# A change to a kernel

A Trainium2 kernel in raw Bass. Each change is traced through the code before it is run; then its result is given, and at the end why.

## The inputs

From the reference program:

~~~python
kernel_name = 'mk_decoder_postln_d2_seqx_r8_e9dd71'
~~~

The reference program's inputs, by name, type and shape:

~~~text
x: float32 [4, 256, 256]
ctx_1024: float32 [4, 256, 128]
fside_BxSx2_0: float32 [4, 256, 2]
L0_attn_Wq: float32 [256, 1024]
L0_attn_Wk: float32 [256, 1024]
L0_attn_Wv: float32 [256, 2048]
L0_attn_Wg: float32 [256, 2048]
L0_attn_Ws: float32 [256, 1024]
L0_attn_Wo: float32 [2048, 256]
L0_attn_g_norm_weight: float32 [128]
L0_xattn_in_proj_w: float32 [256, 128]
L0_xattn_conv_w: float32 [256, 4]
L0_xattn_conv_b: float32 [256]
L0_xattn_x_proj_w: float32 [40, 256]
L0_xattn_dt_proj_w: float32 [256, 8]
L0_xattn_dt_proj_b: float32 [256]
L0_xattn_A_log: float32 [256, 16]
L0_xattn_D: float32 [256]
L0_ffn_w_router: float32 [64, 256]
L0_ffn_wg: float32 [64, 256, 176]
L0_ffn_wv: float32 [64, 256, 176]
L0_ffn_wo: float32 [64, 176, 256]
L0_ffn_swg: float32 [256, 176]
L0_ffn_swv: float32 [256, 176]
L0_ffn_swo: float32 [176, 256]
L1_attn_wq: float32 [256, 256]
L1_attn_bq: float32 [256]
L1_attn_wk: float32 [256, 256]
L1_attn_bk: float32 [256]
L1_attn_wv: float32 [256, 256]
L1_attn_bv: float32 [256]
L1_attn_wo: float32 [256, 256]
L1_attn_bo: float32 [256]
L1_xattn_Wq: float32 [256, 256]
L1_xattn_Wkv: float32 [128, 512]
L1_xattn_Wout: float32 [256, 256]
L1_xattn_bout: float32 [256]
L1_ffn_c_fc: float32 [256, 1024]
L1_ffn_c_proj: float32 [256, 1024]
~~~

## The kernel

This version passes the check below. Parts that the changes do not touch are left out, as marked.

~~~python
import itertools
from contextlib import ExitStack
import numpy as np
import concourse.bass as bass
from concourse import mybir
F32 = mybir.dt.float32
BF16 = mybir.dt.bfloat16
ALU = mybir.AluOpType
ACT = mybir.ActivationFunctionType
AX = mybir.AxisListType
P = 128
B, T, D = 4, 256, 256
TOK = B * T
# ... lines 14 to 21 left out
ET = DI // P
XD = DR + 2 * DS
E, TOPK, F = 64, 6, 176
FH = F // 2
FP = 96
SC = E + 2
NJ = 4
OVER = TOK * TOPK // P
NBLK = E + OVER
COLS = NBLK + NJ
FIXED = E // NJ
RING = 2
# ... lines 34 to 115 left out
def build(nc, a, out):
    with ExitStack() as ctx:
        mem = [ctx]
        def sb(name, shape, dt=F32):
            return mem[-1].enter_context(nc.sbuf_tensor(name, shape, dt))
        def sem(name):
            return ctx.enter_context(nc.semaphore(name))
        ps = ctx.enter_context(nc.psum_tensor("ps", [P, 8, 512], F32))
# ... lines 124 to 126 left out
        ident = sb("ident", [P, P])
# ... lines 128 to 159 left out
        on = sb("on", [P, TILES * 2, DV])
# ... lines 161 to 199 left out
        aux = drive[:, 0:ET]
        aux2 = drive[:, ET:2 * ET]
        mem.pop()
        attn_mem.close()
        x_wkv = sb("x_wkv", [P, 2 * D])
        x_wq = sb("x_wq", [P, KD, D])
        x_wo = sb("x_wo", [P, KD, D])
        x_bo = sb("x_bo", [P, D])
        ident_bf = sb("ident_bf", [P, P], BF16)
        head_sel = sb("head_sel", [P, P])
        pos = sb("pos", [P, TILES, 2])
        ang = sb("ang", [P, TILES, 2, 4])
        turns = sb("turns", [P, TILES, 2, 4])
        cos_sin = sb("cos_sin", [P, TILES, 2, 4])
        x_v = sb("x_v", [P, TILES, D])
        k_st = sb("k_st", [P, TILES, XH, SLOT], BF16)
        moe_mem = ExitStack()
        mem.append(moe_mem)
        key_f32 = sb("key_f32", [P, TILES, D])
        U32 = mybir.dt.uint32
        w_router = sb("w_router", [P, KD, E])
        iota = sb("iota", [P, P])
        tok_id = sb("tok_id", [P, TILES])
        tri_bf = sb("tri_bf", [P, P], BF16)
        ones_bf = sb("ones_bf", [P, P], BF16)
        top_logit = sb("top_logit", [P, TILES])
        score_sum = sb("score_sum", [P, TILES])
        score = sb("score", [P, TILES, SC])
        score_rest = sb("score_rest", [P, TILES, SC])
        top8 = sb("top8", [P, TILES, 8])
        chosen = sb("chosen", [P, TILES, E])
        chosen_bf = sb("chosen_bf", [P, TILES, E], BF16)
        blocks = sb("blocks", [P, E])
        blk_end = sb("blk_end", [P, E])
        blk_row = sb("blk_row", [P, E])
        place = sb("place", [P, TILES, E])
        place8 = sb("place8", [P, TILES, 8])
        slot = sb("slot", [P, TILES, TOPK])
        slot_blk = sb("slot_blk", [P, TILES, TOPK])
        slot_row = sb("slot_row", [P, TILES, TOPK])
        late = sb("late", [P, E])
        blk_expert = sb("blk_expert", [P, 1])
        expert_row = sb("expert_row", [1, P], mybir.dt.int32)
        groups_f = sb("groups_f", [1, 1])
        groups = sb("groups", [1, 2], mybir.dt.int32)
        tok_of = sb("tok_of", [P, COLS], U32)
        tok_cur = sb("tok_cur", [P, NJ], U32)
        tok_code = sb("tok_code", [P, TILES, TOPK])
        spare = sb("spare", [P, COLS])
        row_of = sb("row_of", [P, COLS], U32)
        row_cur = sb("row_cur", [P, NJ], U32)
        row_last = sb("row_last", [P, NJ], U32)
        pick = sb("pick", [P, TOPK, E])
        pick_w = sb("pick_w", [P, TILES, TOPK])
        blk_base = sb("blk_base", [P, E])
        far_base = sb("far_base", [P, E])
        over_gap = sb("over_gap", [P, E])
        hot_mem = ExitStack()
        mem.append(hot_mem)
        row_hot = sb("row_hot", [P, 2, TOPK, P])
        blk_hot = sb("blk_hot", [P, 2, TOPK, COLS])
        code_f, tok_f = blk_hot[:, 0, 0], blk_hot[:, 0, 1]
        prob = row_hot[:].rearrange("p a k n -> p (a k n)")[:, 0:TILES * E].rearrange("p (t e) -> p t e", t=TILES)
        mem.pop()
        hot_mem.close()
        key_rot = sb("key_rot", [P, 2, 2, P])
        key_part = sb("key_part", [P, 3, TILES, D], BF16)
        yg = key_part[:].rearrange("p a b c -> p (a b c)").bitcast(F32).rearrange("p (n d) -> p n d", d=CHUNK * D)
        l_wq = sb("l_wq", [P, KD, D])
        l_wkv = sb("l_wkv", [P, KD, 2 * D])
        l_wo = sb("l_wo", [P, KD, D])
        l_bq = sb("l_bq", [P, 2, KD])
        l_bkv = sb("l_bkv", [P, 2 * D])
        l_bo = sb("l_bo", [P, D])
        head_mask = sb("head_mask", [P, KVW])
        loop_mem = ExitStack()
        mem.append(loop_mem)
        w_gv = sb("w_gv", [P, RING * NJ, KD, 2 * F])
        w_dn = sb("w_dn", [FP, RING * NJ, 2, D])
        y_out = sb("y_out", [P, 2, NJ, D])
# ... lines 280 to 286 stand in the diff
        y_sh = sb("y_sh", [P, TILES, D])
        mem.pop()
        loop_mem.close()
        lqT = sb("lqT", [P, KD, TOK])
        lq_low = sb("lq_low", [P, KD, 512])
        lk = sb("lk", [P, TILES, D])
        lv = sb("lv", [P, TILES, D])
        kv = sb("kv", [P, B * KD, KVW])
        l_den = sb("l_den", [P, TILES, KD, LB])
        l_out = sb("l_out", [P, TILES, D])
        lk_low = l_out
        mem.pop()
        moe_mem.close()
        last_mem = ExitStack()
        mem.append(last_mem)
        rot = sb("rot", [P, 2, 2, 512])
        q_rot = sb("q_rot", [P, TILES, D])
        q_st = sb("q_st", [P, TILES, XH, SLOT], BF16)
        v_cols = sb("v_cols", [P, 2, 2, 4, QUAD])
        att_raw = sb("att_raw", [P, RAW, 256])
        part = sb("part", [P, 3, TILES, D], BF16)
        row_max = sb("row_max", [P, XPAIRS * 16])
        shift = sb("shift", [P, 2, 3, 32], BF16)
        shT = sb("shT", [32, 2, 3 * P], BF16)
        probT = sb("probT", [P, 8, 2, 2 * P])
        x_den = sb("x_den", [P, 2, 256])
        f_cols = sb("f_cols", [P, 3, 2])
        f_sum, f_scale, f_inv = (f_cols[:, n] for n in range(3))
        q_in = sb("q_in", [P, KD, HF], BF16)
        q_out = sb("q_out", [P, KH, D], BF16)
        qsT = k_st[:].rearrange("p a b c -> p (a b c)").rearrange("p (n t) -> p n t", n=XPAIRS)
        row_max4 = row_max[:].rearrange("p (u h m) -> p u h m", u=HALVES, h=2)
        f_in = rot[:].rearrange("p a b c -> p (a b c)").rearrange("p (k n) -> p k n", k=KD)
        f_out = q_rot
        hid_int = rot[:].rearrange("p a b c -> p (a b c)").rearrange("p (t d) -> p t d", d=D)
        x_part = part[:].rearrange("p a b c -> p a (b c)").rearrange("p a (k n) -> p a k n", k=KD)
        hid_f = q_rot[:].rearrange("p a b -> p (a b)").rearrange("p (a b) -> p a b", a=2)
        hid_r = q_st[:].rearrange("p a b c -> p (a b c)").bitcast(F32)[:, 0:2 * HF].rearrange("p (a b) -> p a b", a=2)
        hid_q = hid_int.rearrange("p a b -> p (a b)").bitcast(BF16).rearrange("p (a b) -> p a b", a=4)
        f_max = sb("f_max", [P, 4])
        f_rmax = sb("f_rmax", [P, 4])
        f_back = sb("f_back", [P, 4])
        ksT = sb("ksT", [P, XPAIRS, TOK], BF16)
        mem.pop()
        last_mem.close()
        x_dram = nc.dram_tensor("x_dram", (TOK, D), F32).ap()
        y_dram = nc.dram_tensor("y_dram", (RANKS * TOK + 2 * NJ * P, D), F32).ap()
        shift_dram = nc.dram_tensor("shift_dram", (HALVES, 3, 32 * P), BF16).ap()
        x_dbl_dram = nc.dram_tensor("x_dbl_dram", (XD, TOK), F32).ap()
        x_loaded = sem("x_loaded")
        const_loaded = sem("const_loaded")
        const_set = sem("const_set")
        qks_loaded = sem("qks_loaded")
        vg_loaded = sem("vg_loaded")
        wo_loaded = sem("wo_loaded")
        proj_ready = sem("proj_ready")
        qk_copied = sem("qk_copied")
        s_clipped = sem("s_clipped")
        eT_ready = sem("eT_ready")
        zT_ready = sem("zT_ready")
        lnz_ready = sem("lnz_ready")
        scores_ready = sem("scores_ready")
        scores_masked = sem("scores_masked")
        e_turned = sem("e_turned")
        e_copied = sem("e_copied")
        okT_ready = sem("okT_ready")
        ok_turned = sem("ok_turned")
        zi_ready = sem("zi_ready")
        slots_ready = sem("slots_ready")
        slots_shifted = sem("slots_shifted")
        slots_exp = sem("slots_exp")
        tanh_ready = sem("tanh_ready")
        gate_ready = sem("gate_ready")
        w_turned = sem("w_turned")
        wT_copied = sem("wT_copied")
        read_ready = sem("read_ready")
        read_masked = sem("read_masked")
        o_ready = sem("o_ready")
        squares_ready = sem("squares_ready")
        squares_read = sem("squares_read")
# ... lines 367 to 411 left out
        gathered = [sem(f"gathered{j}") for j in range(NJ)]
        w_loaded = [sem(f"w_loaded{j}") for j in range(NJ)]
        y_stored = [sem(f"y_stored{j}") for j in range(NJ)]
        wkv_loaded = sem("wkv_loaded")
        xg_turned = sem("xg_turned")
# ... lines 417 to 481 left out
        def used_groups(engine):
            engine.wait_ge(route_vec, 6)
            return engine.value_load(groups[0:1, 0:1], min_val=FIXED + 1, max_val=NBLK // NJ)
        @block.sync
        def _(sp):
# ... lines 487 to 493 left out
            for dst, src in ((ident, "ident"), (tri, "tri"), (gn_half, "gnorm")):
# ... lines 495 to 545 left out
            def load_block(e, j, gv, dn):
                sp.dma_start(gv, a["w_gv"][bass.ds(e, 1)].rearrange("a p k n -> (a p) k n")).then_inc(w_loaded[j], 16)
                sp.dma_start(dn, a["w_dn"][bass.ds(e, 1)].rearrange("a p k n -> (a p) k n")).then_inc(w_loaded[j], 16)
            for r in range(RING):
                for j in range(NJ):
                    if r:
                        sp.wait_ge(w_loaded[j], 32 * r)
                    load_block(r * NJ + j, j, w_gv[:, r * NJ + j], w_dn[:, r * NJ + j])
            sp.wait_ge(normed, 16)
            sp.dma_start(x_dram.rearrange("(t p) d -> p t d", p=P), xres[:]).then_inc(x_stored, 16)
# ... lines 556 to 561 left out
            with sp.Fori(0, FIXED // RING - 1) as d:
                for r in range(RING):
                    for j in range(NJ):
                        sp.wait_ge(down_copied, at(d * RING + r, NJ, j + 1) + TILES)
                        sp.sem_inc(load_due, 1)
                        sp.wait_ge(w_loaded[j], at(d, 32 * RING, 32 * (r + RING)))
                        sp.sem_inc(load_due, 1)
                        load_block(d * (RING * NJ) + ((r + RING) * NJ + j), j, w_gv[:, r * NJ + j], w_dn[:, r * NJ + j])
            sp.wait_ge(route_act, 3)
            used = used_groups(sp)
            with sp.Fori(FIXED, used) as i:
                for j in range(NJ):
                    e = sp.value_load(expert_row[0:1, bass.ds(i * NJ + (j - E), 1)], min_val=0, max_val=E - 1)
                    buf = bass.ds((i & 1) * NJ + j, 1)
                    sp.wait_ge(down_copied, at(i - RING, NJ, j + 1) + TILES)
# ... lines 577 to 579 left out
                    load_block(e, j, w_gv[:, buf].rearrange("p a k n -> p (a k) n"),
                               w_dn[:, buf].rearrange("p a k n -> p (a k) n"))
# ... lines 582 to 584 left out
            for j in range(NJ):
                sp.wait_ge(y_stored[j], at(used, 16, 0))
# ... lines 587 to 613 left out
        def _(pe):
# ... lines 615 to 661 left out
            def step(i, last_pair):
# ... lines 663 to 665 left out
                for n in range(2):
                    for t in range(4):
                        c = (4 * n + t) * P
                        last = nc.tensor.transpose(ps[:, X + n, t * P:(t + 1) * P], eT[:, c:c + P], ident[:])
# ... lines 670 to 701 left out
                for n in range(2):
                    for t in range(4):
                        c = (4 * n + t) * P
                        last = nc.tensor.transpose(ps[:, X + n, t * P:(t + 1) * P], okT[:, c:c + P], ident[:])
# ... lines 706 to 711 left out
                for n in range(2):
                    for t in range(4):
                        r = 4 * n + t
                        last = nc.tensor.transpose(ps[:, Y + n, t * P:(t + 1) * P],
                                                   slot_exp[:, 2 * r:2 * r + 2, :].rearrange("p a b -> p (a b)"), ident[:])
# ... lines 717 to 747 left out
                def turn(b):
# ... lines 749 to 751 left out
                    for h in range(2):
                        for t in range(2):
                            last = nc.tensor.transpose(ps[:, AB + b % 2, (2 * h + t) * P:(2 * h + t + 1) * P],
                                                       on[:, 2 * (2 * b + t) + h, :], ident[:])
# ... lines 756 to 787 left out
            for i in range(PAIRS):
                step(i, i == PAIRS - 1)
            pe.wait_ge(wkv_loaded, 16)
            pe.wait_ge(oT_copied, B * PAIRS)
            def project_keys(tiles):
                for t in tiles:
                    if t >= 4:
                        pe.wait_ge(xv_copied, t - 3)
                    mm(bank(t % 4), ctxT[:, t * P:(t + 1) * P], x_wkv[:], start=True, stop=True).then_inc(xproj_ready, 1)
            project_keys(range(TILES))
            def turn_x(n):
                for b in range(B):
                    pe.wait_ge(normed, 8 * n + 2 * b + 2)
                    for k in range(KD):
                        for t in range(2):
                            last = nc.tensor.transpose(ps[:, b, k * 256 + t * P:k * 256 + (t + 1) * P],
                                                       xres[:, 2 * b + t, k * P:(k + 1) * P], ident[:])
                    last.then_inc(x_turned, 1)
            for b in range(B):
                pe.wait_ge(y_gated, b + 1)
                for t in range(2):
                    mm(ps[:, X + b, t * 256:t * 256 + 256], ident[:], xres[:, 2 * b + t, :], start=True, stop=False)
                    for e in range(ET):
                        last = mm(ps[:, X + b, t * 256 + e * P:t * 256 + (e + 1) * P], v[:, 2 * b + e, t * P:(t + 1) * P],
                                  ident[:], start=False, stop=(e == ET - 1))
                last.then_inc(y_turned, 1)
            pe.wait_ge(xv_copied, TILES)
            turn_x(1)
            pe.wait_ge(moe_consts, 96)
            for t in range(TILES):
                if t % 2 == 0:
                    pe.wait_ge(xT_copied, t // 2 + 1)
                for k in range(KD):
                    last = mm(ps[:, X, t * E:(t + 1) * E], xT[:, k, t * P:(t + 1) * P], w_router[:, k, :],
                              start=(k == 0), stop=(k == KD - 1))
            last.then_inc(route_mm, 1)
            def gate_up(j, x_of, w):
                for k in range(KD):
                    last = mm(ps[:, j, 0:2 * F], x_of(k), w(k), start=(k == 0), stop=(k == KD - 1))
                last.then_inc(gv_ready, 1)
            def turn_hid(n, j, bk):
                pe.wait_ge(hid_ready, n + 1)
                for f in range(2):
                    last = nc.tensor.transpose(ps[0:FH, bk, f * P:(f + 1) * P], hid[:, j, f * FH:(f + 1) * FH], ident[:])
                last.then_inc(hid_turned, 1)
            def down(n, j, bk, w):
                pe.wait_ge(hidT_copied, n + 1)
                for f in range(2):
                    last = mm(ps[:, bk, 256:512], hidT[:, j, f * P:(f + 1) * P], w(f), start=(f == 0), stop=(f == 1))
                last.then_inc(down_ready, 1)
            def shared_up(tiles):
                for t in tiles:
                    if t >= NJ:
                        pe.wait_ge(down_copied, t - NJ + 1)
                    gate_up(t % NJ, lambda k: xT[:, k, t * P:(t + 1) * P], lambda k: sh_gv[:, k, :])
            def shared_down(tiles):
                for t in tiles:
                    turn_hid(t, t % NJ, t % NJ)
                for t in tiles:
                    down(t, t % NJ, t % NJ, lambda f: sh_dn[:, f, :])
            pe.wait_ge(layer_loaded, 128)
            shared_up(range(NJ))
            pe.wait_ge(route_vec, 2)
            pe.wait_ge(pool_set, 6)
            for t in range(TILES):
                for q in range(t + 1):
                    last = mm(ps[:, X + 1, t * E:(t + 1) * E], ones_bf[:] if q < t else tri_bf[:], chosen_bf[:, q, :],
                              start=(q == 0), stop=(q == t))
            for t in range(TILES):
                last = mm(ps[:, Y, 0:E], ones_bf[:], chosen_bf[:, t, :], start=(t == 0), stop=(t == TILES - 1))
            last.then_inc(route_mm, 1)
            shared_down(range(NJ))
            shared_up(range(NJ, TILES))
            for n in range(TILES * TOPK):
                t, k = n // TOPK, n % TOPK
                pe.wait_ge(hot_scaled, n + 1)
                last = mm(ps[:, Y + 1, 0:COLS], row_hot[:, t % 2, k, :], blk_hot[:, t % 2, k, :], start=(n == 0),
                          stop=(n == TILES * TOPK - 1))
                if k == TOPK - 1:
                    last.then_inc(hot_used, 1)
# ... lines 868 to 879 stand in the diff
                    pe.wait_ge(down_copied, at(i, NJ, j + 1) + TILES - NJ)
                    gate_up(2 * j + 1, lambda k: xgT[:, j, k * P:(k + 1) * P], lambda k: gv(j, k))
                def turn_up(j):
                    turn_hid(i * NJ + (j + TILES), j, 2 * j + 1)
                for j in range(NJ):
                    up_g(j)
                    if j >= 2:
# ... lines 887 to 905 stand in the diff
            pe.wait_ge(down_copied, at(used, NJ, 0) + TILES)
            pe.wait_ge(xgT_copied, at(used, NJ, NJ))
            def turn_key(n, bk):
                for t in range(TILES):
                    last = nc.tensor.transpose(bank(bk).bitcast(BF16)[:, t * P:(t + 1) * P],
                                               k_st[:, t, 2 * n:2 * n + 2, :].rearrange("p a b -> p (a b)"), ident_bf[:])
                last.then_inc(heads_turned, 1)
            pe.wait_ge(stacked, 6)
            for n in range(EARLY_KEYS):
                if n >= 8 and n % 2 == 0:
                    pe.wait_ge(ksT_copied, (n - 8) // 2 + 1)
                elif n >= 8:
                    pe.wait_ge(keys_moved, (n - 9) // 2 + 1)
                turn_key(n, n % 8)
            pe.wait_ge(ksT_copied, EARLY_KEYS // 2)
            pe.wait_ge(keys_moved, EARLY_KEYS // 2)
            def turn_added(b):
                pe.wait_ge(normed, 16 + 2 * b + 2)
                if b:
                    pe.wait_ge(xT_copied, 4 * TURN["x2"] + b)
                for k in range(KD):
                    for t in range(2):
                        last = nc.tensor.transpose(ps[:, 0, k * 256 + t * P:k * 256 + (t + 1) * P],
                                                   xres[:, 2 * b + t, k * P:(k + 1) * P], ident[:])
                last.then_inc(x_turned, 1)
            def project_q(b):
                c = slice((b % 2) * 256, (b % 2) * 256 + 256)
                for m in range(KD):
                    for k in range(KD):
                        last = mm(ps[:, 4 + 2 * m + b // 2, c], l_wq[:, k, m * P:(m + 1) * P],
                                  xT[:, k, b * 256:(b + 1) * 256], start=(k == 0), stop=(k == KD - 1))
                    last.then_inc(lproj_ready, 1)
            def project_kv(t):
                pe.wait_ge(xT_copied, 4 * TURN["x2"] + t // 2 + 1)
                if t >= 2:
                    pe.wait_ge(lkv_added, 2 * (t - 2) + 2)
                for k in range(KD):
                    last = mm(bank(1 + t % 2), xT[:, k, t * P:(t + 1) * P], l_wkv[:, k, :], start=(k == 0), stop=(k == KD - 1))
                last.then_inc(lproj_ready, 1)
            def keys_values(b):
                pe.wait_ge(k_done, 2 * b + 2)
                if b:
                    pe.wait_ge(kv_masked, LINEAR_VEC["kv", b - 1])
                for m in range(KD):
                    c, o = slice(m * P, (m + 1) * P), 256 * m
                    for t in range(2):
                        mm(ps[:, 3, o:o + P], lk[:, 2 * b + t, c], lv[:, 2 * b + t, c], start=(t == 0), stop=(t == 1))
                    for t in range(2):
                        last = mm(ps[:, 3, o + P:o + KVW], lk[:, 2 * b + t, c], ones[:, 0:LB], start=(t == 0), stop=(t == 1))
                last.then_inc(kv_ready, 1)
            def read_state(t):
                b = t // 2
                pe.wait_ge(elu_done, 2 * b + 2)
                pe.wait_ge(kv_masked, LINEAR_VEC["kv", b])
                if t < 2:
                    pe.wait_ge(elu_split, 8)
                elif t < 4:
                    pe.wait_ge(kv_masked, LINEAR_VEC["read", t - 2])
                elif t > 4:
                    pe.wait_ge(kv_masked, LINEAR_VEC["read", t - 3])
                for m in range(KD):
                    last = mm(ps[:, READ_BANK[t], m * KVW:(m + 1) * KVW], lqT[:, m, t * P:(t + 1) * P], kv[:, KD * b + m, :],
                              start=True, stop=True)
                last.then_inc(kv_ready, 1)
            def turn_batch(src, b, bk):
                for k in range(KD):
                    for t in range(2):
                        last = nc.tensor.transpose(ps[:, bk, k * 256 + t * P:k * 256 + (t + 1) * P],
                                                   src[:, 2 * b + t, k * P:(k + 1) * P], ident[:])
                last.then_inc(x_turned, 1)
            def turn_read(b):
                pe.wait_ge(kv_masked, LINEAR_VEC["read", 2 * b + 1])
                if b < 2:
                    pe.wait_ge(elu_split, 16)
                else:
                    pe.wait_ge(xT_copied, 4 * TURN["att0"] + b - 1)
                turn_batch(l_out, b, 5 + 2 * (b % 2))
            def mix_read(b):
                pe.wait_ge(xT_copied, 4 * TURN["att0"] + b + 1)
                for t in (2 * b, 2 * b + 1):
# ... lines 986 to 1160 left out
            def turn_last(b):
                pe.wait_ge(normed, 32 + 2 * b + 2)
                for k in range(KD):
                    for t in range(2):
                        last = nc.tensor.transpose(ps[:, 4 + b, k * 256 + t * P:k * 256 + (t + 1) * P],
                                                   xres[:, 2 * b + t, k * P:(k + 1) * P], ident[:])
# ... lines 1167 to 1201 left out
                              start=(k == 0), stop=(k == KH - 1))
                if half != 0:
                    last.then_inc(f_out_ready, 1)
            turn_last(0)
            pe.wait_ge(unit_free, len(UNITS))
            project_att(1, x_wo, range(4, TILES))
            turn_last(1)
            pe.wait_ge(ternary, 4)
            up(0)
            turn_last(2)
            up(1)
            turn_last(3)
            for t in range(TILES - 1):
                turn_h(t)
                if t + 2 < TILES:
                    up(t + 2)
                down_f(t)
            for half in range(2):
                turn_h(TILES - 1, half)
            for half in range(2):
                down_f(TILES - 1, half)
        @block.gpsimd
        def _(pool):
            nc.gpsimd.memset(x_pad[:, :, :, 0:DC - 1], 0.0).then_inc(pool_set, 1)
            G = nc.gpsimd
            pool.wait_ge(scan_consts, 48)
            for e in range(ET):
                pool.wait_ge(u_ready, e + 1)
                G.tensor_scalar(y[:, e], u[:, e], s_cols[:, e, DC + 2:DC + 3], None, ALU.mult).then_inc(pool_set, 1)
            pool.wait_ge(pool_set, 3)
            def drive_of(m):
                n, e = m // 2, m % 2
                pool.wait_ge(b_loaded[n % 2], 16 * (n // 2 + 1))
                if m >= LEADS:
                    pool.wait_ge(scanned, m - LEADS + 1)
                G.tensor_tensor(drive_buf(m), du[:, e], b_row[:, n % 2], ALU.mult).then_inc(drive_ready, 1)
            def read_of(m, last_scan):
                n, e = m // 2, m % 2
                pool.wait_ge(c_loaded[n % 2], 16 * (n // 2 + 1))
                pool.wait_ge(scanned, last_scan + 1)
                G.tensor_tensor(state_of(m), state_of(m), c_row[:, n % 2], ALU.mult).then_inc(read_out, 1)
                pool.wait_ge(read_out, m + 1)
                if m >= 2:
                    pool.wait_ge(y_added, m - 1)
                G.tensor_tensor(y[:, e], y[:, e], state_of(m), ALU.add).then_inc(y_added, 1)
            def read_and_drive(reads, drives, behind):
                for k in range(max(len(reads), len(drives))):
                    for m in reads[k:k + 1]:
                        read_of(m, max(m, *behind))
                    for m in drives[k:k + 1]:
                        drive_of(m)
            for e in range(ET):
                pool.wait_ge(softplus_step, 4 + 2 * e)
                G.tensor_tensor(du[:, e], delta[:, e], u[:, e], ALU.mult).then_inc(pool_set, 1)
            pool.wait_ge(pool_set, 3 + ET)
            for i in range(1, PAIRS):
                read_and_drive(early_reads(i), early_drives(i), (0, *units_at((i, "front"))))
                read_and_drive(units_at((i, "masks")), units_at((i + 1, "front")), (0, *units_at((i, "masks2"))))
                if i < PAIRS - 1:
                    pool.wait_ge(zT_ready, i + 2)
                read_and_drive(units_at((i, "masks2")), [], (0, 0))
            read_and_drive(early_reads(PAIRS), [], (0, 0))
            pool.wait_ge(y_turned, 4)
            G.memset(ones_bf[:], 1.0).then_inc(pool_set, 1)
            G.memset(k_st[:, :, :, SHIFT:SHIFT + 3], 1.0).then_inc(pool_set, 1)
            G.memset(k_st[:, :, :, SHIFT + 3:SLOT], 0.0).then_inc(pool_set, 1)
            pool.wait_ge(layer_loaded, 128)
            pi = float(np.pi)
            for half, freq in enumerate((1.0, 0.01)):
                for n in range(2):
                    out = ang[:, :, n, half::2]
                    G.tensor_scalar(out, pos[:], freq, (0.5 * pi, 0.0)[n], ALU.mult, ALU.add).then_inc(angle, 1)
            pool.wait_ge(angle, 4)
            G.tensor_scalar(turns[:], ang[:], 0.5 / pi, ROUND, ALU.mult, ALU.add).then_inc(angle, 1)
            pool.wait_ge(angle, 5)
            G.tensor_scalar(turns[:], turns[:], -ROUND, -2.0 * pi, ALU.add, ALU.mult).then_inc(angle, 1)
            pool.wait_ge(angle, 6)
            G.tensor_tensor(ang[:], ang[:], turns[:], ALU.add).then_inc(angle, 1)
            pool.wait_ge(angle, 7)
            in_pi = 3.1415925
# ... lines 1282 to 1299 stand in the diff
                        pool.wait_ge(down_copied, NJ * (i - 1) + j + 1 + TILES)
                        scatter(i % 2, j, row_of[:, NJ * (i - 1) + j:NJ * (i - 1) + j + 1])
            used = used_groups(pool)
            with pool.Fori(FIXED, used) as i:
                for j in range(NJ):
                    pool.wait_ge(gathered[j], at(i, 16, 16))
                    pool.sem_inc(gather_due, 1)
                    pool.wait_ge(y_stored[j], at(i, 16, -16))
                    pool.sem_inc(gather_due, 1)
                G.tensor_copy(tok_cur[:], tok_of[:, bass.ds(i * NJ + NJ, NJ)]).then_inc(tok_picked, 1)
                pool.wait_ge(tok_picked, at(i, 1, 1 - FIXED))
                pool.sem_inc(gather_due, 1)
                G.tensor_copy(row_cur[:], row_of[:, bass.ds(i * NJ - NJ, NJ)]).then_inc(row_picked, 1)
                pool.wait_ge(row_picked, at(i, 1, 1 - FIXED))
                for j in range(NJ):
# ... lines 1315 to 1321 stand in the diff
            G.tensor_copy(row_last[:], row_of[:, bass.ds(used * NJ - NJ, NJ)]).then_inc(last_picked, 1)
            pool.wait_ge(last_picked, 1)
            for j in range(NJ):
                pool.wait_ge(down_copied, at(used, NJ, j + 1 - NJ + TILES))
                pool.sem_inc(gather_due, 1)
                scatter(0, j, row_last[:, j:j + 1])
            def add_bias(bias):
                for b in range(B):
                    r = xres[:, 2 * b:2 * b + 2, :]
                    G.tensor_tensor(r, r, bias[:].unsqueeze(1).to_broadcast([P, 2, D]), ALU.add).then_inc(bias_added, 1)
            pool.wait_ge(x_turned, 4 * TURN["x2"] + 4)
            pool.wait_ge(elu_done, 8)
            add_bias(l_bo)
            G.memset(q_st[:, 0:6, :, SHIFT:SLOT], 0.0).then_inc(pool_set, 1)
            pool.wait_ge(bias_added, B)
            pool.wait_ge(attended, TILES)
            G.memset(v_cols[:], 0.0).then_inc(pool_set, 1)
            G.memset(q_st[:, 6:8, :, SHIFT:SLOT], 0.0).then_inc(pool_set, 1)
            pool.wait_ge(pool_set, 11)
            for s in range(2):
                den = QUAD // 2 + XD_H * s
                G.memset(v_cols[:, s, :, :, den:den + XD_H], 1.0).then_inc(pool_set, 1)
            pool.wait_ge(x_turned, 4 * TURN["x3"] + 4)
            pool.wait_ge(stacked, 14)
            add_bias(x_bo)
            pool.wait_ge(xv_copied, TILES)
            pool.wait_ge(pool_set, 13)
            def place_v(s):
                b, half, first = s % STEPS // 2, s % 2, s // STEPS * (GH * XD_H) + 4 * XD_H * (s % 2)
                pool.wait_ge(pv_ready, s + 1)
                G.tensor_copy(v_cols[:, half, :, :, XD_H * half:XD_H * (half + 1)],
                              x_v[:, 2 * b:2 * b + 2, first:first + 4 * XD_H].rearrange("p t (h d) -> p t h d", h=4)
                              ).then_inc(v_placed, 1)
            def split_shift(u):
                c, parts, n = slice(32 * u, 32 * (u + 1)), shift[:, u % 2], 5 * u
                pool.wait_ge(unit_free, UNIT["rows", 8 * u + 7] + 1)
                if u >= 2:
                    pool.wait_ge(unit_ready, UNIT["shift", u - 2] + 1)
                G.tensor_scalar(parts[:, 0], row_max[:, c], -1.0, None, ALU.mult).then_inc(shift_split, 1)
                pool.wait_ge(shift_split, n + 1)
                G.tensor_tensor(row_max[:, c], row_max[:, c], parts[:, 0], ALU.add).then_inc(shift_split, 1)
                pool.wait_ge(shift_split, n + 2)
                G.tensor_scalar(parts[:, 1], row_max[:, c], -1.0, None, ALU.mult).then_inc(shift_split, 1)
                pool.wait_ge(shift_split, n + 3)
                G.tensor_tensor(row_max[:, c], row_max[:, c], parts[:, 1], ALU.add).then_inc(shift_split, 1)
                pool.wait_ge(shift_split, n + 4)
                G.tensor_scalar(parts[:, 2], row_max[:, c], -1.0, None, ALU.mult).then_inc(shift_split, 1)
            for s in range(XGROUPS * STEPS):
                place_v(s)
                if s == 1:
                    split_shift(0)
                    split_shift(1)
                elif s >= 4 and s % 4 == 0 and s // 4 + 1 < HALVES:
                    split_shift(s // 4 + 1)
            def back_of(t):
                c = slice(t % 4, t % 4 + 1)
                pool.wait_ge(h_max, 2 * t + 2)
                G.tensor_scalar(f_back[:, c], f_max[:, c], f_scale[:, 1:2], 1.0 / 255, ALU.mult,
                                ALU.mult).then_inc(out_normed, 1)
            def norm_out(t):
                pool.wait_ge(ln_scale, 2 * (14 + t) + 2)
                G.tensor_scalar(xres[:, t, :], xres[:, t, :], moments[:, t, 0:1], ln_rstd[:, t:t + 1], ALU.subtract,
                                ALU.mult).then_inc(out_normed, 1)
            for t in range(TILES):
                back_of(t)
                if t >= 2:
                    norm_out(t - 2)
            norm_out(TILES - 2)
        @block.scalar
        def _(act):
            def f(out, in_, func, **kw):
                return nc.scalar.activation(out, in_, func, **kw)
            def copy_qk(i, pieces):
                for n in pieces:
                    act.wait_ge(proj_ready, at(i, 14, n + 1))
                    dst = (qT, kT)[n // 2]
                    f(dst[:, (n % 2) * 512:(n % 2) * 512 + 512], bank(PJ + n % 2), ACT.Copy).then_inc(qk_copied, 1)
            def exp_slots(i):
                for n in range(2):
                    act.wait_ge(s_clipped, at(i, 2, n + 1))
# ... lines 1402 to 1568 left out
            def hidT_of(n, j, bk):
                act.wait_ge(hid_turned, n + 1)
                f(hidT[:, j, :], ps[0:FH, bk, 0:2 * P], ACT.Copy).then_inc(hidT_copied, 1)
# ... lines 1572 to 1595 left out
            def xgT_of(i, j, first):
                act.wait_ge(xg_turned, at(i, NJ, j + 1))
# ... lines 1598 to 1600 left out
            def group(i, side=None):
                for j in range(NJ):
                    g_tanh_of(i * NJ + (j + TILES), j, 2 * j + 1)
                    if side and j == 1:
                        side(0)
                    if j >= 2:
                        hidT_of(i * NJ + (j - 2 + TILES), j - 2, 2 * (j - 2) + 1)
                for j in range(NJ):
                    if j + 2 < NJ:
                        hidT_of(i * NJ + (j + 2 + TILES), j + 2, 2 * (j + 2) + 1)
                    xgT_of(i + 1, j, False)
                    if side and j:
                        side(j)
# ... lines 1614 to 1632 left out
            for i in range(FIXED):
                if i in (8, 10, 12):
                    group(i, lambda q: cast_key(i // 2 - 4, q))
                elif i > 12:
                    group(i, lambda q: stack_key(i - 10, q))
                else:
                    group(i)
            with act.Fori(FIXED, used_groups(act)) as i:
                group(i)
# ... lines 1642 to 1823 left out
        def _(dve):
# ... lines 1825 to 2048 left out
            def per_tile(col, n):
                return col.unsqueeze(2).to_broadcast([P, TILES, n])
# ... lines 2051 to 2110 left out
            V.tensor_scalar(tok_of[:], tok_f, -ROUND, None, ALU.add).then_inc(route_vec, 1)
# ... lines 2112 to 2116 left out
            V.tensor_scalar(groups[:, 0:1], groups_f[:], float(FIXED), None, ALU.add).then_inc(route_vec, 1)
# ... lines 2118 to 2153 left out
            def group(i, half=None, side=None):
                for j in range(NJ):
                    hidden(i * NJ + (j + TILES), j, 2 * j + 1)
                for j in range(NJ):
                    if side:
                        side(j)
                    dve.wait_ge(down_ready, i * NJ + (j + TILES + 1))
                    if half is None:
                        dve.wait_ge(y_stored[j], at(i, 16, 0))
                    elif i > 1:
                        dve.wait_ge(y_stored[j], at(i, 16, -16))
                    V.tensor_scalar(y_out[:, half or 0, j, :], ps[:, 2 * j + 1, 256:512], 0.5, None, ALU.mult).then_inc(down_copied, 1)
# ... lines 2166 to 2188 left out
            for i in range(TILES):
                group(i, (i + 1) % 2)
                rotate_key(i)
            for i in range(TILES, FIXED):
                group(i, (i + 1) % 2, lambda q: side_work(i, q))
            with dve.Fori(FIXED, used_groups(dve)) as i:
                group(i)
# ... lines 2196 to 2460 left out
def host_layout(inp):
# ... lines 2462 to 2468 left out
    col = {n: g["L0_xattn_" + n].reshape(ET, P, -1) for n in ("conv_w", "conv_b", "dt_proj_b", "D", "A_log")}
    out = dict(
# ... lines 2471 to 2474 left out
        ident=np.eye(P, dtype=np.float32), tri=np.concatenate([t, np.ones((P, P), np.float32), t], 1),
        ctxT=g["ctx_1024"].reshape(TOK, CTX).T, w_in=g["L0_xattn_in_proj_w"].T, xp_w=kp(g["L0_xattn_x_proj_w"].T),
        dt_w=g["L0_xattn_dt_proj_w"].T,
        s_cols=np.concatenate([col[n] for n in ("conv_w", "conv_b", "dt_proj_b", "D")], 2).transpose(1, 0, 2),
        a_log=col["A_log"].transpose(1, 0, 2),
    )
    def ffn(gate, value, down):
        lead = gate.shape[:-2]
        gv = np.concatenate([gate, value], -1).reshape(*lead, KD, P, 2 * F)
        return np.moveaxis(gv, -3, -2), np.moveaxis(down.reshape(*lead, 2, FH, D), -3, -2)
    out["w_router"] = kp(g["L0_ffn_w_router"].T)
    out["w_gv"], rows = ffn(g["L0_ffn_wg"], g["L0_ffn_wv"], g["L0_ffn_wo"])
    out["w_dn"] = np.concatenate([rows, np.zeros((E, FP - FH, 2, D), np.float32)], 1)
# ... lines 2488 to 2503 left out
    for quad, half, s, d in itertools.product(range(4), range(2), range(2), range(XD_H)):
# ... lines 2505 to 2522 left out
~~~

## The check

Each version is built for the chip and then run in the instruction-level simulator with its race detector on. The run must end, and the outputs must be finite and agree with the reference within bounds. A version can fail by a data race, a semaphore race, a deadlock, NaN or inf, wrong values, a read of memory that it has not written, or a refusal by the build. The simulator fills memory that was never written with NaN and refuses most reads of bytes that still belong to an earlier tile. The race detector takes semaphore waits and drains, with what follows from them, as order. Queue order serves between TensorE's matmuls and transposes, except in the row-tile case below; on another engine it does not order a compute instruction's write after an earlier compute instruction's read, whatever the distance. It also counts as data races, when nothing orders them, two engines on one PSUM bank and 32-partition quadrant, reads included; two matmuls from different row tiles of one tiling mode into one bank and quadrant; and two Pool instructions in which different Q7 cores both read or both write the same 16 partitions, the cores being counted from each operand's start partition. A wait on an engine's compute instruction covers its earlier compute instructions. Most reads of SBUF or PSUM bytes last written under another tensor's name are refused, padding included.

## Change 1, to the kernel above

~~~diff
--- before.py
+++ after.py
@@ -280,7 +280,7 @@
         g_th = sb("g_th", [P, NJ, F])
         hid = sb("hid", [P, NJ, F])
         hidT = sb("hidT", [FH, NJ, 2 * P])
-        xg = sb("xg", [P, NJ, D])
+        xg = sb("xg", [P, 2, NJ, D])
         xgT = sb("xgT", [P, NJ, KD * P])
         sh_gv = sb("sh_gv", [P, KD, 2 * F])
         sh_dn = sb("sh_dn", [FH, 2, D])
@@ -868,12 +868,12 @@
             pe.wait_ge(route_vec, 4)
             nc.tensor.transpose(ps[0:1, Y, 0:P], blk_expert[:], ident[:]).then_inc(route_mm, 1)
             shared_down(range(NJ, TILES))
-            def turn_g(i, j):
+            def turn_g(i, j, half):
                 pe.wait_ge(gathered[j], at(i, 16, 16))
                 for k in range(KD):
-                    last = nc.tensor.transpose(ps[:, 2 * j, k * P:(k + 1) * P], xg[:, j, k * P:(k + 1) * P], ident[:])
+                    last = nc.tensor.transpose(ps[:, 2 * j, k * P:(k + 1) * P], xg[:, half, j, k * P:(k + 1) * P], ident[:])
                 last.then_inc(xg_turned, 1)
-            def group(i, gv, dn):
+            def group(i, half, gv, dn):
                 def up_g(j):
                     pe.wait_ge(xgT_copied, at(i, NJ, j + 1))
                     pe.wait_ge(w_loaded[j], at(i, 32, 32))
@@ -887,19 +887,19 @@
                         turn_up(j - 2)
                 for j in range(NJ):
                     down(i * NJ + (j + TILES), j, 2 * j + 1, lambda f: dn(j, f))
-                    turn_g(i + 1, j)
+                    turn_g(i + 1, j, half)
                     if j + 2 < NJ:
                         turn_up(j + 2)
             pe.wait_ge(down_copied, TILES)
             pe.wait_ge(route_act, 3)
             for j in range(NJ):
-                turn_g(0, j)
+                turn_g(0, j, 0)
             with pe.Fori(0, FIXED // RING) as d:
                 for r in range(RING):
-                    group(d * RING + r, lambda j, k: w_gv[:, r * NJ + j, k, :], lambda j, f: w_dn[0:FH, r * NJ + j, f, :])
+                    group(d * RING + r, (r + 1) % 2, lambda j, k: w_gv[:, r * NJ + j, k, :], lambda j, f: w_dn[0:FH, r * NJ + j, f, :])
             used = used_groups(pe)
             with pe.Fori(FIXED, used) as i:
-                group(i, lambda j, k: w_gv[:, bass.ds((i & 1) * NJ + j, 1), k, :].rearrange("p a n -> p (a n)"),
+                group(i, 0, lambda j, k: w_gv[:, bass.ds((i & 1) * NJ + j, 1), k, :].rearrange("p a n -> p (a n)"),
                       lambda j, f: w_dn[0:FH, bass.ds((i & 1) * NJ + j, 1), f, :].rearrange("p a n -> p (a n)"))
             def copy_x_wait(n):
                 pe.wait_ge(xT_copied, 4 * TURN[f"x{n}"] + 4)
@@ -1282,18 +1282,23 @@
             G.tensor_scalar(ang[:], ang[:], in_pi, -in_pi, ALU.min, ALU.max).then_inc(angle, 1)
             pool.wait_ge(route_vec, 5)
             pool.wait_ge(x_stored, 16)
-            def gather(j, col):
-                G.indirect_dma_start(xg[:, j, :], None, x_dram, bass.IndirectOffsetOnAxis(ap=col, axis=0)
+            def gather(half, j, col):
+                G.indirect_dma_start(xg[:, half, j, :], None, x_dram, bass.IndirectOffsetOnAxis(ap=col, axis=0)
                                      ).then_inc(gathered[j], 16)
             def scatter(half, j, col):
                 G.indirect_dma_start(y_dram, bass.IndirectOffsetOnAxis(ap=col, axis=0), y_out[:, half, j, :], None
                                      ).then_inc(y_stored[j], 16)
-            for j in range(NJ):
-                gather(j, tok_of[:, j:j + 1])
+            for i in range(2):
+                for j in range(NJ):
+                    if i:
+                        pool.wait_ge(gathered[j], 16)
+                    gather(i, j, tok_of[:, NJ * i + j:NJ * i + j + 1])
             for i in range(FIXED):
                 for j in range(NJ):
-                    pool.wait_ge(xg_turned, NJ * i + j + 1)
-                    gather(j, tok_of[:, NJ * (i + 1) + j:NJ * (i + 1) + j + 1])
+                    if i < FIXED - 1:
+                        pool.wait_ge(xg_turned, NJ * i + j + 1)
+                        pool.wait_ge(gathered[j], 16 * (i + 2))
+                        gather(i % 2, j, tok_of[:, NJ * (i + 2) + j:NJ * (i + 2) + j + 1])
                     if i == 1 and j == 0:
                         pool.wait_ge(rows_placed, 1)
                     if i:
@@ -1315,7 +1320,7 @@
                     pool.sem_inc(gather_due, 1)
                     pool.wait_ge(xg_turned, at(i, NJ, j + 1))
                     pool.sem_inc(gather_due, 1)
-                    gather(j, tok_cur[:, j:j + 1])
+                    gather(0, j, tok_cur[:, j:j + 1])
                     pool.wait_ge(down_copied, at(i, NJ, j + 1 - NJ + TILES))
                     pool.sem_inc(gather_due, 1)
                     scatter(0, j, row_cur[:, j:j + 1])
~~~

### Trace

1. The hunks in the diff's order.
   - `xg` becomes `[P, 2, NJ, D]`: 8192 bytes per partition instead of 4096. `xgT`, `sh_gv`, `sh_dn` and `y_sh` are allocated after it.
   - PE `turn_g` takes a `half` and reads `xg[:, half, j, ...]`; the bank stays `2 * j`, and `gathered[j]` and `xg_turned` are the semaphores. `group` takes `half` too.
   - The PE calls: `turn_g(0, j, 0)`, the fixed loop with `(r + 1) % 2`, the dynamic loop with 0.
   - Pool: `gather` takes a half, two groups are gathered in advance, the fixed loop gathers group `i + 2` with an added wait on `gathered[j]`, and its last trip gathers nothing.
   - The dynamic Pool loop gathers into half 0.

2. Constants: E = 64, NJ = 4, so FIXED = 16; RING = 2; OVER = 1024*6/128 = 48, NBLK = 112, COLS = 116. From its uses, `at(i, a, b)` is a*i + b. The largest column in the fixed gathers is 4*(14+2)+3 = 67, below 116. The waits on `route_vec` 5 and `x_stored` 16 still precede all gathers, so `tok_of` and `x_dram` are covered as before.

3. Does each group sit in the half PE reads? The prologue puts group 0 in half 0 and group 1 in half 1.
   - Pool trip 0 puts group 2 in half 0, trip 1 group 3 in half 1, trip 7 group 9 in half 1, trip 14 group 16 in half 0. Trip 15 skips the gather.
   - PE: `turn_g(0, j, 0)` reads group 0. Group 0 (r = 0) turns group 1 from half 1; group 1 (r = 1) turns group 2 from half 0; group 8 turns 9 from half 1; group 15 (r = 1) turns 16 from half 0.
   - Dynamic trip 16 gathers group 17 into half 0, and PE `group(16, 0, ...)` turns group 17 from half 0. The parity agrees everywhere, including the handover at 16.

4. Can a gather overwrite rows PE still reads? Trip i writes half i%2, last holding group i, after `pool.wait_ge(xg_turned, NJ * i + j + 1)`.
   - The count for group g, block j is 4g+j+1: trip 0, j = 0 waits 1, the first turn; trip 14, j = 3 waits 60, the turn of group 14.
   - The increment is on the last transpose of that block. TensorE matmuls complete in program order, so both halves of the row are read.
   - Dynamic trip 16 waits 4*16+j+1 = 65 to 68, the turns of group 16 in half 0. The write-after-read closes in every trip.

5. Can `gathered[j]` be met by a mixture? The Trainium skill warns that two DMAs in flight on one semaphore let a wait for a multiple of 16 pass before the earlier transfer has landed.
   - Prologue: group 1 is issued after `pool.wait_ge(gathered[j], 16)`, so group 0 has landed.
   - Trip 0: group 2 is issued after 32, groups 0 and 1 landed. Trip 7: after 144, groups 0 to 8. Trip 14: after 256, groups 0 to 15.
   - Thus one gather per semaphore is in flight. PE waits 16 for group 0, 32 for group 1, 272 for group 16, each reached only when that group is complete. A value already one step higher still satisfies a `wait_ge` rightly. The same run-ahead stands in the `w_loaded` prologue, with a wait on `32 * r` before the next load.

6. Does the count meet the dynamic loop? The fixed part issues 17 gathers per j: 2 in the prologue and 15 in trips 0 to 14. That totals 272. Pool trip 16 waits `at(i, 16, 16)` = 272, so it is met exactly. It then issues group 17, raising the total to 288, which PE group 16 awaits for `turn_g(17)`. The last trip, i = used-1, gathers group `used`, and PE turns it. The totals match the old ones.

7. Can a cycle form? Pool trip i waits for the turn of group i, done by PE in group i-1, whose own wait on `gathered[j]` needs gather i, issued two trips earlier.
   - The added wait on 16*(i+2) needs gather i+1, issued one trip earlier and depending on no later engine work.
   - The scatter then waits for `down_copied` of group i-1. PE group i-1 needs gather i, already issued, and does not need the scatter in front of it.
   - On trip 15 the scatter of group 14 needs `down_copied` 4*14+j+1+8, produced by DVE group 14, whose `y_stored` wait is 16*13, met by scatters 0 to 12, all issued by then. No cycle appears.

8. The skipped last trip also drops `xg_turned` 61 to 64. Does a scatter depend on it? `scatter(1, j, ...)` for group 14 reads `y_out` half 1, written by DVE group 14 with `(14 + 1) % 2` = 1; `down_copied` guards it. The DVE write of group 14 itself followed scatters 0 to 12 through `y_stored`. The turn waits guarded the gathers into `xg`, and on trip 15 no `xg` write happens. The `rows_placed` wait at i = 1, j = 0 stays outside the new `if`, so it is kept before the first scatter.

9. Are the operands legal? `xg[:, half, j, :]` is a `[128, 256]` slice with contiguous fp32 rows; partitions come from dim 0. `half` is a Python integer everywhere, even in the dynamic loops, so no new register-held offset arises. PE output banks 0, 2, 4, 6 and their xgT waits in `up_g` are unchanged. Every byte read from half 0 or 1 was written by a gather under the name `xg`.

10. Could the extra 4096 bytes upset neighbours? `loop_mem` starts with `w_gv` 8*2*352*4 = 22528, `w_dn` 16384 and `y_out` 8192, so 47104 bytes lie ahead of `g_th`.
    - `xg` follows `g_th`, `hid` and `hidT`, so those keep their places; `xgT`, `sh_gv`, `sh_dn`, `y_sh` move up by 4096.
    - `lqT` onward reuse the base of `loop_mem`: 8192+4096+8192+8192 plus `kv`, `l_den` and an 8192 `l_out`. The definitions of KVW and LB are left out.
    - Half 1 is last read in PE group 15 and half 0 in the final turn, before the following parts' `xgT_copied` wait.
    - `sh_gv` and `sh_dn` are loaded by lines left out, and attention tensors may lie under their new places. The total space cannot be formed, since many base tensors are left out. No printed line shows a conflict.

11. Weighing: the riskiest new access is the gather of group i+2 into half i%2 while group i+1 is pending. It is closed by the pair `pool.wait_ge(xg_turned, NJ * i + j + 1)` and `pool.wait_ge(gathered[j], 16 * (i + 2))`. The remaining doubt is the shifted addresses and the unformed space total. The forecast is that the version passes.

Verdict before the run: it passes the check (chance of passing: 77 in 100).

### Result

The version failed with a semaphore race.

~~~text
SemaphoreRace: DVE (I-9630) waits for semaphore $186 y_stored0 >= 16, which can be met by Pool (I-5441) (incremented it to 16) and also by Pool (I-5477) (incremented it to 32): on hardware the wait may pass after either.
~~~

## Trying a fix

The message names DVE's wait for `y_stored0` >= 16 and two Pool increments. In the fixed part only group 2 has that value: `at(i, 16, -16)` at i = 2. The scatter in Pool trip 1 (group 0) raises the count to 16, the one in trip 2 (group 1) to 32. Before the second scatter Pool waits for `down_copied` 13, DVE group 1, and for turns and gathers; none proves the first scatter complete or DVE's wait passed. `gather(i % 2, ...)` set it off: group 2 is now gathered in trip 0, ahead of the first scatter, so DVE can reach its wait sooner; the trip 1 gathers likely masked the gap. The repair must order each scatter after the previous one on its semaphore. Waiting in Pool covers all fixed trips and keeps both halves in use; the dynamic loop already has such a wait.

~~~diff
--- before.py
+++ after.py
@@ -1303,4 +1303,6 @@
                         pool.wait_ge(rows_placed, 1)
                     if i:
+                        if i > 1:
+                            pool.wait_ge(y_stored[j], 16 * (i - 1))
                         pool.wait_ge(down_copied, NJ * (i - 1) + j + 1 + TILES)
                         scatter(i % 2, j, row_of[:, NJ * (i - 1) + j:NJ * (i - 1) + j + 1])
~~~

Trip 2 waits for 16 and trip 15 for 224, exactly the scatters already issued on that semaphore, so each later increment follows those DVE counts. Trip 16 continues with its own wait for 240. Each new wait needs only earlier scatters, so no cycle arises, and no memory is added. The remaining risk is a second fault behind the first, in left-out lines or at the shifted addresses. Chance of passing: 86 in 100.

The patched version passed the check.

The run confirms that the reported race is gone and no second fault shows; the patched version was not run on a chip. It does not test the tries' "likely" about the trip 1 gathers. The try's "must" is too strict: ordering the later scatter's increments after DVE's wait would also remove this race. The patch cures the fault: from trip 2 on, the fixed loop keeps one scatter in flight per `y_stored[j]`. It gives up the overlap of two successive scatters of one `j` there; the early gathers and both halves of `xg` stay.

## Why change 1 failed

The Trainium skill's DMA page says two DMAs in flight on one semaphore can mix their 16 increments. Before the change DVE's wait for `down_ready` of group 2 implied that PE had turned all of that group, and its gathers for j = 1 to 3 stood behind the first scatter on the Pool queue: likely the protection.

On a chip DVE could overwrite `y_out` half 1 while that scatter still reads it; not run.

The trace in hindsight. Step 5 asked the right question, "Can `gathered[j]` be met by a mixture?", but only of `gathered`; no step asked it of `y_stored[j]`, whose waits the diff leaves unchanged. Step 7 used `y_stored` only for deadlock. Step 8 then said "The DVE write of group 14 itself followed scatters 0 to 12 through `y_stored`". The count is right, 16*13 = 208, but it assumed that 208 means scatters 0 to 12 complete. Scatter 13 can be in flight by then, so its increments may stand in for missing ones of scatter 12.

Listing what lies on the Pool queue between the first scatter and DVE's group-2 wait, before and after, would have pointed to it. Step 11 ranked another access as riskiest. Apart from this fault, step 10's "Half 1 is last read in PE group 15" is false: PE group 14 turns group 15 from half 1, and PE group 15 turns group 16 from half 0.

To carry over. When a change moves or drops DMAs on a shared queue, check every semaphore on which two transfers can be in flight, including ones the diff does not touch: the moved DMAs' completion may have been what ordered the others. Apply the mixed-count test to each: an increment that a wait does not count must come after that wait, or after the increments that it counts, unless the waiting engine already knows the counted transfers complete through its other waits.
